# A change to a kernel

A Trainium2 kernel in Tile for eight cores. Each change is traced through the code before it is run; then its result is given, and at the end why.

## The reference

~~~python
import numpy as np
import jax
import jax.numpy as jnp
def _softmax(x, axis=-1):
    return jax.nn.softmax(x, axis=axis)
def _gelu(x):
    return jax.nn.gelu(x, approximate=True)
def _silu(x):
    return jax.nn.silu(x)
def _sigmoid(x):
    return jax.nn.sigmoid(x)
def _layernorm(x, axis=-1, eps=1e-5):
    m = jnp.mean(x, axis=axis, keepdims=True)
    v = jnp.var(x, axis=axis, keepdims=True)
    return (x - m) / jnp.sqrt(v + eps)
def _scatter_add(tgt, idx, src, axis=0):
    return tgt.at[idx].add(src)
def _segment_sum(src, seg, n):
    return jax.ops.segment_sum(src, seg, n)
kernel_name = 'mk_rec_standalone_d1_rec_c916c6'
def setup_float32(seed: int = 0):
    np.random.seed(seed)
    _w = jnp.asarray
    def _rec_inputs():
        import jax
        import jax.numpy as jnp
        _rk = jax.random.key(0)
        r_embedded_features = -0.000611745 + 1.00059 * jax.random.normal(jax.random.fold_in(_rk, 1), (1024, 39, 16), jnp.float32)
        return r_embedded_features
    r_embedded_features = _rec_inputs()
    def _L0_rec_setup():
        import jax, jax.numpy as jnp
        import numpy as np
        B, F0, D = (4096, 39, 16)
        CIN = [128, 128, 128]
        def _cin_layer(X0, Xi, W, b):
            H = W.shape[0]
            F0_, Fi = (X0.shape[1], Xi.shape[1])
            Wr = W.reshape(H, F0_, Fi)
            return jnp.einsum('hjk,bjd,bkd->bhd', Wr, X0, Xi) + b[None, :, None]
        key = jax.random.key(0)
        ks = jax.random.split(key, 4)
        x = jax.random.normal(ks[0], (B, F0, D), dtype=jnp.float32)
        fields = [F0] + CIN
        inp = {'embedded_features': x}
        for i in range(len(CIN)):
            cin = F0 * fields[i]
            cout = fields[i + 1]
            kw = jax.random.fold_in(ks[1], i)
            inp[f'W{i}'] = jax.random.normal(kw, (cout, cin), dtype=jnp.float32) / np.sqrt(cin)
            inp[f'b{i}'] = jnp.zeros((cout,), dtype=jnp.float32)
        return inp
    _L0_rec_all = _L0_rec_setup()
    _L0_rec_in = {k: v for k, v in _L0_rec_all.items() if k in ('W0', 'b0', 'W1', 'b1', 'W2', 'b2', )}
    del _L0_rec_all
    return {
        "r_embedded_features": r_embedded_features,
        "L0_rec_W0": _L0_rec_in["W0"],
        "L0_rec_b0": _L0_rec_in["b0"],
        "L0_rec_W1": _L0_rec_in["W1"],
        "L0_rec_b1": _L0_rec_in["b1"],
        "L0_rec_W2": _L0_rec_in["W2"],
        "L0_rec_b2": _L0_rec_in["b2"],
    }
def reference_float32(r_embedded_features, L0_rec_W0, L0_rec_b0, L0_rec_W1, L0_rec_b1, L0_rec_W2, L0_rec_b2):
    import jax
    import jax.numpy as jnp
    def _L0_rec_ref(embedded_features, W0, b0, W1, b1, W2, b2):
        import jax, jax.numpy as jnp
        import numpy as np
        B, F0, D = (4096, 39, 16)
        CIN = [128, 128, 128]
        def _cin_layer(X0, Xi, W, b):
            H = W.shape[0]
            F0_, Fi = (X0.shape[1], Xi.shape[1])
            Wr = W.reshape(H, F0_, Fi)
            return jnp.einsum('hjk,bjd,bkd->bhd', Wr, X0, Xi) + b[None, :, None]
        X0 = embedded_features
        Ws = [(W0, b0), (W1, b1), (W2, b2)]
        Xi = X0
        res = []
        for W, b in Ws:
            Xi = _cin_layer(X0, Xi, W, b)
            res.append(Xi.sum(axis=2))
        return jnp.concatenate(res, axis=1)
    y = _L0_rec_ref(r_embedded_features, L0_rec_W0, L0_rec_b0, L0_rec_W1, L0_rec_b1, L0_rec_W2, L0_rec_b2)
    return y
_drawn_inputs = setup_float32
def setup_float32(seed=0):
    import zlib
    import numpy as np
    out = dict(_drawn_inputs(seed))
    spreads = {'L0_rec_b0': (0.0, 0.1), 'L0_rec_b1': (0.0, 0.1), 'L0_rec_b2': (0.0, 0.1)}
    factors = {}
    for name, (base, spread) in spreads.items():
        noise = np.random.default_rng([zlib.crc32(name.encode()), seed]).standard_normal(out[name].shape)
        drawn = base * np.exp(spread * noise) if base else spread * noise
        out[name] = jnp.asarray(drawn.astype(out[name].dtype))
    for name, factor in factors.items():
        out[name] = (out[name] * factor).astype(out[name].dtype)
    return out
def setup_inputs():
    return {k: jnp.asarray(v).astype(jnp.bfloat16) for k, v in setup_float32(0).items()}
def reference(**inputs):
    out = reference_float32(**{k: v.astype(jnp.float32) for k, v in inputs.items()})
    return jax.tree.map(lambda v: v.astype(jnp.bfloat16), out)
~~~

## The kernel

This version passes the check below.

~~~python
from contextlib import ExitStack
import concourse.bass as bass
from concourse import mybir
from concourse.masks import make_identity
BF = mybir.dt.bfloat16
F32 = mybir.dt.float32
ACTF = mybir.ActivationFunctionType
MULT = mybir.AluOpType.mult
ADD = mybir.AluOpType.add
ET = mybir.EngineType
AXX = mybir.AxisListType.X
F = 39
D = 16
H = 128
P = 128
NB = [16, 32, 32, 32, 16]
NC = len(NB)
B0 = [sum(NB[:c]) for c in range(NC)]
BL = B0[-1]
PEB = (0, 1, 3, 4)
XR = 59
def input_shard_spec():
    return {"r_embedded_features": (("core_a", "core_b", "hbm"), None, None),
            "L0_rec_W2": (("core_a", "core_b", "hbm"), None)}
def view(ap, dims, off=0, parts=None, p0=0):
    p = ap.ap[0]
    return bass.AP(ap.tensor, ap.offset + p0 * p[0] + off, [[p[0], parts or p[1]]] + [list(x) for x in dims])
def kernel(tc, ins, outs):
    nc = tc.nc
    x0 = ins["r_embedded_features"]
    w0, w1, w2 = (ins["L0_rec_W%d" % i] for i in range(3))
    b0, b1, b2 = (ins["L0_rec_b%d" % i] for i in range(3))
    out = outs[0]
    with (
        tc.tile_pool(name="const", bufs=1) as cst,
        tc.tile_pool(name="zp", bufs=4) as zp,
        tc.tile_pool(name="bp", bufs=2) as bp,
        tc.tile_pool(name="ps", bufs=2, space=bass.MemoryType.PSUM) as ps,
        tc.tile_pool(name="ps1", bufs=1, space=bass.MemoryType.PSUM) as ps1,
        tc.tile_pool(name="dr", bufs=1, space=bass.MemoryType.DRAM) as dr,
        ExitStack() as ms,
    ):
        ms.enter_context(tc.manual_schedule(engines={ET.PE, ET.DVE, ET.Activation, ET.SP, ET.Pool}))
        def ctile(shape, dt, name):
            return cst.tile(shape, dt, name=name)
        wb = ctile([P, 58, F], BF, "wb")
        w1n = bp.tile([P, F * H], BF, name="w1n", tag="wn", bufs=1)
        bb = ctile([P, 3], BF, "bb")
        w0v = w0[:, :].rearrange("h (j k) -> h j k", j=F)
        def load_w1(a, b):
            nc.sync.dma_start(out=w1n[:, a * H:b * H], in_=w1[:, a * H:b * H])
        xt0 = ctile([P, 256], BF, "xt0")
        xt = ctile([F, 2048], BF, "xt")
        xs = dr.tile([XR, 2048], BF, name="xs")
        x0v = x0[:, :, :].rearrange("b j d -> j b d")
        def load_x(dst, r0, r1, ba, bb_):
            nc.sync.dma_start(out=dst[r0:r1, ba * D:bb_ * D].rearrange("p (b d) -> p b d", d=D),
                              in_=x0v[r0 % F:r0 % F + r1 - r0, ba:bb_, :])
        nc.vector.memset(xt0[64:P, :], 0.0)
        load_x(xt0, 0, F, 0, NB[0])
        load_x(xt0, F, 64, 0, NB[0])
        nc.sync.dma_start(out=wb[:, 0:F, :], in_=w0v)
        nc.sync.dma_start(out=wb[:, F:58, :], in_=w0v[:, 0:58 - F, :])
        load_w1(36, 39)
        load_w1(0, 4)
        e1_ = B0[2]
        load_x(xs, 0, F, 0, e1_)
        load_x(xs, F, XR, NB[0], e1_)
        ident = ctile([P, P], BF, "ident")
        make_identity(nc, ident[:])
        load_w1(4, 12)
        for i, b in enumerate((b0, b1, b2)):
            nc.sync.dma_start(out=bb[:, i:i + 1], in_=b[:].unsqueeze(1))
        b1x = ctile([P, H], BF, "b1x")
        b2w = ctile([P, H], BF, "b2w")
        def load_bx(t, bias):
            v = bias[:]
            nc.sync.dma_start(out=t[:], in_=bass.AP(v.tensor, v.offset, [[0, P], [1, H]]))
        load_bx(b1x, b1)
        load_w1(12, 20)
        wz = ctile([P, 512], BF, "wz")
        nc.vector.memset(wz[:], 0.0)
        def warm(k, n=512):
            wp = ps1.tile([P, 512], F32, name="wp", tag="acc1")
            for _ in range(k):
                nc.tensor.matmul(wp[:, 0:n], lhsT=wz[:, 0:P], rhs=wz[:, 0:n], start=True, stop=True)
        warm(5)
        idd = ctile([P, 59], BF, "idd")
        nc.vector.tensor_copy(out=idd[:, 0:F], in_=ident[:, 0:F])
        nc.vector.tensor_copy(out=idd[:, F:59], in_=ident[:, 0:59 - F])
        sel = ctile([P, 8, 3, F], BF, "sel")
        nc.vector.tensor_copy(out=sel[:, 7, :, :], in_=view(ident[:], [[0, 3], [1, F]]))
        nc.vector.tensor_copy(out=sel[:, 0:7, :, :], in_=view(idd[:], [[3, 7], [1, 3], [1, F]]))
        rsel = ctile([P, 4, 4, 32], BF, "rsel")
        mask = ctile([P, 8], F32, "mask")
        mask2 = ctile([P, 2], F32, "mask2")
        xq = ctile([P, 16, 40], BF, "xq")
        e1 = ctile([P, P], BF, "e1")
        e16 = ctile([P, P], BF, "e16")
        bf = ctile([P, 3], F32, "bf")
        b2x = ctile([P, 1], F32, "b2x")
        for r in range(4):
            nc.scalar.copy(out=rsel[:, r, :, :], in_=view(ident[:], [[0, 4], [4, 32]], r))
        nc.gpsimd.memset(xq[:, :, 39:40], 1.0)
        for t, val in ((e1, 1.0), (e16, float(D))):
            nc.gpsimd.memset(t[:], 0.0)
            nc.gpsimd.memset(t[0:1, :], val)
        def small_consts():
            nc.vector.tensor_reduce(out=mask[:], in_=ident[:].rearrange("p (b d) -> p b d", d=D), axis=AXX, op=ADD)
            nc.vector.tensor_reduce(out=mask2[:], in_=mask[:].rearrange("p (q e) -> p e q", e=2), axis=AXX, op=ADD)
            nc.vector.tensor_scalar_mul(out=b2x[:], in0=bf[:, 2:3], scalar1=16.0)
        wa = ctile([P, F, 58], BF, "wa")
        nc.gpsimd.tensor_copy(out=wa[:, :, F:58], in_=wb[:, 0:F, 0:58 - F])
        nc.gpsimd.tensor_copy(out=wa[:, 33:F, 0:F], in_=wb[:, 33:F, :])
        ws = ctile([P, 7, 3, F], BF, "ws")
        w0t = ctile([117, 7, H], BF, "w0t")
        def w0_add(eng, a, b):
            ns = 3 if b < 7 else 2
            eng.tensor_tensor(out=ws[:, a:b, 0:ns, :], in0=view(wa[:], [[3, b - a], [1, ns], [59, F]], 3 * a),
                                    in1=view(wb[:], [[3 * F, b - a], [F, ns], [F + 1, F]], 3 * F * a), op=ADD)
        def w0_tr():
            for a, b in ((0, 4), (4, 7)):
                tpw = ps1.tile([117, b - a, H], BF, name="tpw", tag="res") if a == 0 else \
                    ps.tile([117, b - a, H], BF, name="tpw", tag="t")
                for t in range(a, b):
                    m = 117 if t < 6 else 78
                    nc.tensor.transpose(tpw[0:m, t - a, :], view(ws[:], [[1, m]], t * 117), ident[:])
                if a == 0:
                    nc.scalar.copy(out=w0t[:, 0:4, :], in_=tpw[:])
                else:
                    nc.scalar.copy(out=w0t[:, 4:6, :], in_=tpw[:, 0:2, :])
                    nc.scalar.copy(out=w0t[0:78, 6, :], in_=tpw[0:78, 2, :])
        ar = ctile([117, 2048], BF, "ar")
        xsv = xs[:, :]
        XW = xsv.ap[0][0]
        def xsrc(dims, off):
            return bass.AP(xsv.tensor, xsv.offset + off, [list(x) for x in dims])
        def load_bt(c):
            n, o = NB[c] * D, B0[c] * D
            bt = bp.tile([117, 7, n], BF, name="bt", tag="bt")
            nc.sync.dma_start(out=ar[:, o:o + n], in_=xsrc([[0, 3], [XW, F], [1, n]], o))
            for s in range(3):
                nt = 7 if s < 2 else 6
                nc.sync.dma_start(out=bt[s * F:(s + 1) * F, 0:nt, :], in_=xsrc([[XW, F], [3 * XW, nt], [1, n]], o + s * XW))
            return bt
        def load_xr_nat(c, xr=None):
            n, o = NB[c] * D, B0[c] * D
            xr = xr or bp.tile([P, 12, n], BF, name="xr", tag="xr")
            nc.sync.dma_start(out=xr[:, 9:12, :], in_=xsrc([[0, 128], [XW, 3], [1, n]], o + 36 * XW))
            return xr
        def load_xg(c, xr, g, eng=None):
            n, o = NB[c] * D, B0[c] * D
            (eng or nc.sync).dma_start(out=xr[:, g, :], in_=xsrc([[XW, 4], [0, 32], [1, n]], o + 4 * g * XW))
        def load_xr(c, xr, ga, gb, eng=None):
            n, o = NB[c] * D, B0[c] * D
            for j in range(4):
                (eng or nc.sync).dma_start(out=xr[32 * j:32 * j + 32, ga:gb, :],
                                           in_=xsrc([[0, 32], [4 * XW, gb - ga], [1, n]], o + (4 * ga + j) * XW))
        w1t = ctile([P, F, H], BF, "w1t")
        w2t = ctile([P, F, H], BF, "w2t")
        w2p = ctile([P, 5, H], BF, "w2p")
        w2m = ctile([P, 624], BF, "w2m")
        def w2_load():
            v = w2[:, :]
            nc.sync.dma_start(out=w2p[0:112, :, :], in_=bass.AP(v.tensor, v.offset, [[640, 7], [F * H, 16], [1, 640]]))
            nc.sync.dma_start(out=w2p[112:128, 0:4, :], in_=w2[:, 35 * H:39 * H])
        def w2_share():
            tpw = ps.tile([P, 624], BF, name="tpw3", tag="t")
            for b in range(5):
                m = 128 if b < 4 else 112
                nc.tensor.transpose(tpw[:, b * 128:b * 128 + m], w2p[0:m, b, :], ident[0:m, 0:m])
            nc.scalar.copy(out=w2m[:], in_=tpw[:])
            return gather(w2m[:], 624, "w2g")
        def w2_place(w2g, b):
            na = 8 if b < 4 else 7
            nc.scalar.copy(out=view(w2t[:], [[5 * H, na], [16, 8], [1, 16]], b * H),
                           in_=view(w2g[:], [[16, na], [624, 8], [1, 16]], b * 128))
        def prep_w(dst, i0, srcs, eng=0, defer=None):
            for q in range(0, len(srcs), 8):
                n = min(8, len(srcs) - q)
                tpw = ps.tile([P, 8, H], BF, name="tpw2", tag="t")
                for i in range(n):
                    nc.tensor.transpose(tpw[:, i, :], srcs[q + i], ident[:])
                if defer is not None:
                    defer.append(lambda tpw=tpw, q=q, n=n: (nc.vector.tensor_copy if eng else nc.scalar.copy)(
                        out=dst[:, i0 + q:i0 + q + n, :], in_=tpw[:, 0:n, :]))
                elif eng:
                    nc.vector.tensor_copy(out=dst[:, i0 + q:i0 + q + n, :], in_=tpw[:, 0:n, :])
                else:
                    nc.scalar.copy(out=dst[:, i0 + q:i0 + q + n, :], in_=tpw[:, 0:n, :])
        def w1g(g):
            return [view(w1n[:], [[4, 128]], 4 * g * H + r) for r in range(4)]
        x1 = ctile([P, 2048], BF, "x1")
        def l1_mm(acc, z, m, a, b, last=6):
            for t in range(a, b):
                nc.tensor.matmul(acc[:], lhsT=w0t[0:m, t, :], rhs=z[0:m, t - a, :], start=(t == 0), stop=(t == last))
        def rep_x1(c):
            n, o = NB[c] * D, B0[c] * D
            xk = bp.tile([P, 4, n], BF, name="xk", tag="xk")
            for r in range(4):
                rp = ps.tile([P, n], F32, name="rp", tag="g" if r < 2 else "t")
                nc.tensor.matmul(rp[:], lhsT=view(rsel[:], [[1, 128]], r * 128), rhs=x1[:, o:o + n], start=True, stop=True)
                nc.scalar.copy(out=xk[:, r, :], in_=rp[:])
            return xk
        def x1_evac(c, acc):
            n, o = NB[c] * D, B0[c] * D
            nc.scalar.activation(out=x1[:, o:o + n], in_=acc[:], func=ACTF.Identity, bias=bf[:, 0:1])
        nps = []
        xq_evac = []
        def l1_first():
            n = NB[0] * D
            ap_ = ps.tile([117, n], F32, name="selp", tag="g")
            nc.tensor.matmul(ap_[:], lhsT=view(sel[:], [[1, 117]], 7 * 117), rhs=xt0[:], start=True, stop=True)
            nc.scalar.copy(out=ar[:, 0:n], in_=ap_[:])
            nc.scalar.copy(out=wa[:, 0:33, 0:F], in_=wb[:, 0:33, :])
            for g in range(3):
                load_xg(0, xr[0], g)
            load_w1(20, 28)
            zs = []
            bqs = []
            for q in range(4):
                a, b = 2 * q, min(2 * q + 2, 7)
                m = 117 if b < 7 else 78
                bq = ps.tile([117, 2, n], F32, name="selp", tag=("acc2", "g")[q % 2])
                for t in range(a, b):
                    nc.tensor.matmul(bq[0:m, t - a, :], lhsT=view(sel[:], [[1, m]], t * 117), rhs=xt0[:],
                                     start=True, stop=True)
                bqs.append((bq, m, a, b))
            for q in (0, 1, 3, 2):
                bq, m, a, b = bqs[q]
                if q == 2:
                    nc.vector.memset(view(wb[:], [[F + 1, F]]), 0.0)
                    w0_add(nc.vector, 0, 4)
                    w0_add(nc.vector, 4, 6)
                    w0_add(nc.vector, 6, 7)
                    load_xr(0, xr[0], 3, 9, nc.gpsimd)
                z = ctile([117, 2, n], BF, "z0%d" % q)
                nc.vector.tensor_tensor(out=z[0:m, 0:b - a, :], in0=bq[0:m, 0:b - a, :],
                                        in1=view(ar[:], [[0, b - a], [1, n]], 0, parts=m), op=MULT)
                zs.append((z, m, a, b))
            warm(3)
            prep_w(w1t, 36, [view(w1n[:], [[1, 128]], j * H) for j in (36, 37, 38)])
            late = []
            prep_w(w1t, 0, w1g(0), 1, late)
            w0_tr()
            nc.vector.tensor_copy(out=bf[:], in_=bb[:])
            late.pop()()
            np0 = ps.tile([P, 2, n], F32, name="np0", tag="acc2")
            for i in range(2):
                nc.tensor.matmul(np0[:, i, :], lhsT=view(ident[:], [[0, 128]], 36 + i),
                                 rhs=xt0[:], start=True, stop=True)
            acc = ps1.tile([P, n], F32, name="acc1", tag="acc1")
            for z, m, a, b in zs:
                l1_mm(acc, z, m, a, b, 5)
            x1_evac(0, acc)
            np1 = ps.tile([P, n], F32, name="np1", tag="t")
            nc.tensor.matmul(np1[:], lhsT=view(ident[:], [[0, 128]], 38), rhs=xt0[:], start=True, stop=True)
            prep_w(w1t, 4, w1g(1) + w1g(2), 0, late)
            zn = zp.tile([P, 3, n], BF, name="zs", tag="zs", bufs=4)
            nc.vector.tensor_tensor(out=zn[:, 0:2, :], in0=np0[:], in1=view(x1[:], [[0, 2], [1, n]], 0), op=MULT)
            nc.vector.tensor_tensor(out=zn[:, 2, :], in0=np1[:], in1=x1[:, 0:n], op=MULT)
            xk = bp.tile([P, 4, n], BF, name="xk", tag="xk")
            for h in range(2):
                rp = ps.tile([P, 2, n], F32, name="rp", tag="g")
                for r in range(2):
                    nc.tensor.matmul(rp[:, r, :], lhsT=view(rsel[:], [[1, 128]], (2 * h + r) * 128), rhs=x1[:, 0:n],
                                     start=True, stop=True)
                nc.scalar.copy(out=xk[:, 2 * h:2 * h + 2, :], in_=rp[:])
            late.pop()()
            nps.append(zn)
            return xk
        def l1_z(c, bt, a, b, eng, tag):
            n, o = NB[c] * D, B0[c] * D
            m = 117 if b < 7 else 78
            z = zp.tile([P, b - a, n], BF, name="zl", **tag)
            eng.tensor_tensor(out=z[0:m, :, :], in0=bt[0:m, a:b, :],
                              in1=view(ar[:], [[0, b - a], [1, n]], o, parts=m), op=MULT)
            return z
        def layer1(c, bt, mid=None, z7=None):
            n, o = NB[c] * D, B0[c] * D
            acc = ps1.tile([P, n], F32, name="acc1", tag="acc1")
            for a, b in ((0, 2), (2, 4), (4, 6), (6, 7)) if c == 1 else ((0, 3), (3, 6), (6, 7)):
                m = 117 if b < 7 else 78
                z = z7 if b == 7 and z7 else l1_z(c, bt, a, b, nc.vector, dict(tag="z"))
                l1_mm(acc, z, m, a, b)
            x1_evac(c, acc)
            if c == 1:
                return None
            xd = dr.tile([P, n], BF, name="xd%d" % c)
            nc.sync.dma_start(out=xd[:, :], in_=x1[:, o:o + n])
            if mid:
                mid()
            xk = bp.tile([P, 4, n], BF, name="xk", tag="xk")
            xdv = xd[:, :]
            nc.sync.dma_start(out=xk[:], in_=bass.AP(xdv.tensor, xdv.offset, [[0, 4], [4 * n, 32], [1, 4 * n]]))
            return xk
        x2t = ctile([P, 16, P], BF, "x2t")
        G = ctile([P, 40, P], BF, "G")
        G4 = ctile([P, 40, NB[-1]], BF, "G4")
        def l2_acc(c):
            n, ng = NB[c] * D, NB[c] // 8
            if c == NC - 1:
                accs = [ps.tile([P, H], F32, name="acc2", tag="acc2")[:], ps1.tile([P, H], F32, name="acc2b", tag="acc1")[:]]
                for a in accs:
                    nc.tensor.matmul(a, lhsT=e1[:], rhs=b1x[:], start=True, stop=False)
                return accs
            acc = ps.tile([P, n], F32, name="acc2", tag="acc2")
            if c in PEB:
                nc.tensor.matmul(acc[:], lhsT=e1[:], rhs=view(b1x[:], [[0, ng], [1, H]]), start=True, stop=False)
            return [acc[:, i * H:(i + 1) * H] for i in range(ng)] + [acc[:]]
        def l2_mm(c, acc, k, z, stop, groups=None):
            ng = NB[c] // 8
            for i in groups or range(ng):
                nc.tensor.matmul(acc[i], lhsT=z[:, i * H:(i + 1) * H], rhs=w1t[:, k, :],
                                 start=(c not in PEB and i == 0 and k == 36),
                                 stop=stop and (i == ng - 1 or c == NC - 1))
        def nat_z(c, xr, eng):
            n, o = NB[c] * D, B0[c] * D
            if eng is nc.vector:
                z = zp.tile([P, 3, n], BF, name="zs", tag="zs", bufs=4)
                eng.tensor_tensor(out=z[:], in0=xr[:, 9:12, :], in1=view(x1[:], [[0, 3], [1, n]], o), op=MULT)
            else:
                z = zp.tile([P, 3, n], BF, name="nz", tag="nz", bufs=1)
                for i in range(3):
                    eng.tensor_tensor(out=z[:, i, :], in0=xr[:, 9 + i, :], in1=x1[:, o:o + n], op=MULT)
            return z
        def l2_nat(c, acc, z):
            for i in range(3):
                l2_mm(c, acc, 36 + i, z[:, i, :], False)
        def l2_unit(c, acc, xr, xk, r, ga, gb, last=False):
            n = NB[c] * D
            z = zp.tile([P, gb - ga, n], BF, name="z", tag="z")
            nc.vector.tensor_tensor(out=z[:], in0=xr[:, ga:gb, :], in1=view(xk[:], [[0, gb - ga], [1, n]], r * n), op=MULT)
            if last and c == NC - 1:
                for i in range(NB[c] // 8):
                    for g in range(ga, gb):
                        l2_mm(c, acc, 4 * g + r, z[:, g - ga, :], g == gb - 1, [i])
            else:
                for g in range(ga, gb):
                    l2_mm(c, acc, 4 * g + r, z[:, g - ga, :], last and g == gb - 1)
        def l2_gz(c, xr, xk, g):
            n = NB[c] * D
            z = zp.tile([P, 4, n], BF, name="zs", tag="zs", bufs=4)
            nc.vector.tensor_tensor(out=z[:], in0=xk[:], in1=view(xr[:], [[0, 4], [1, n]], g * n), op=MULT)
            return z
        def l2_g(c, acc, xr, xk, g, last=False, z=None):
            if z is None:
                z = l2_gz(c, xr, xk, g)
            for r in range(4):
                l2_mm(c, acc, 4 * g + r, z[:, r, :], last and r == 3)
        def l2_end(c, acc):
            t0 = B0[c] // 8
            if c not in PEB:
                nt = NB[c] // 8
                raw = zp.tile([P, nt, H], F32, name="raw", tag="raw", bufs=1)
                nc.scalar.copy(out=raw[:], in_=acc[-1].rearrange("p (t k) -> p t k", k=H))
                nc.gpsimd.tensor_tensor(out=x2t[:, t0:t0 + nt, :], in0=raw[:], in1=view(b1x[:], [[0, nt], [1, H]]), op=ADD)
            elif c < NC - 1:
                nc.scalar.copy(out=x2t[:, t0:t0 + NB[c] // 8, :], in_=acc[-1])
            else:
                for i in range(NB[c] // 8):
                    nc.scalar.copy(out=x2t[:, t0 + i, :], in_=acc[i])
        bd = ctile([P, 16, 2, 40], BF, "bd")
        def prep_bd_x():
            tpx = ps1.tile([P, 16, 40], BF, name="tpx", tag="res")
            for t in range(16):
                nc.tensor.transpose(tpx[:, t, 0:F], xt[0:F, t * 128:(t + 1) * 128], ident[0:F, 0:F])
            return lambda: nc.scalar.copy(out=xq[:, :, 0:F], in_=tpx[:, :, 0:F])
        def prep_bd(a, b_):
            for b in range(a, b_):
                nc.scalar.activation(out=bd[:, :, b, :], in_=xq[:], func=ACTF.Copy, scale=mask2[:, b:b + 1])
        def gram_g(c):
            nt, t0 = NB[c] // 8, B0[c] // 8
            gps = [ps.tile([P, nt, 2, 40], F32, name="gp", tag=("g", "t")[i % 2]) for i in range(4)]
            for t in range(nt):
                for i in range(4):
                    nc.tensor.matmul(gps[i][:, t, :, :], lhsT=x2t[32 * i:32 * i + 32, t0 + t, :],
                                     rhs=bd[32 * i:32 * i + 32, t0 + t, :, :], start=True, stop=True)
            for i in range(4):
                dst = view(G[:], [[8, nt], [1, 2], [P, 40]], B0[c] + 2 * i)
                if c == NC - 1:
                    dst = view(G4[:], [[8, nt], [1, 2], [NB[c], 40]], 2 * i)
                if c == NC - 1 and i % 2 == 1 or c == NC - 2 and i == 3:
                    pend.append((dst, gps[i]))
                else:
                    nc.scalar.copy(out=dst, in_=gps[i][:])
        pend = []
        def flush():
            for dst, gp in pend:
                nc.vector.tensor_copy(out=dst, in_=gp[:])
            pend.clear()
        r0s = ctile([P, P], BF, "r0s")
        r0t = ctile([P, 48, D - 2], F32, "r0t")
        def r0_sum(a, b):
            v = x1[:, a * D:b * D].rearrange("p (b d) -> p b d", d=D)
            w = D // 2
            while w:
                t = r0s[:, a:b].unsqueeze(2) if w == 1 else r0t[:, 0:b - a, D - 2 * w:D - w]
                nc.gpsimd.tensor_tensor(out=t, in0=v[:, :, 0:w], in1=v[:, :, w:2 * w], op=ADD)
                v, w = t, w // 2
        def gather(src, w, name):
            every = ctile([src.shape[0], 8, w], BF, name)
            with tc.collective(replica_groups=[list(range(8))], shared_outs=[every[:]], sems=1) as cc:
                (recv,) = cc.sems
                inc = cc.remote_dma_broadcast_einops(every[:], src, remote_sem=recv, repeat="R p f -> S p R f")
                cc.wait_inc(recv, inc, acquire=[every[:]])
            return every
        outv = out[:, :].rearrange("(r b) h -> b r h", r=8)
        xr = {0: bp.tile([P, 12, NB[0] * D], BF, name="xr", tag="xr")}
        xk = {0: l1_first()}
        bt = load_bt(1)
        load_w1(28, 36)
        xr[1] = bp.tile([P, 12, NB[1] * D], BF, name="xr", tag="xr")
        load_x(xs, 0, F, e1_, B0[3])
        load_x(xs, F, XR, e1_, B0[3])
        load_xr(1, xr[1], 0, 6)
        load_xr(1, xr[1], 6, 9)
        load_xr_nat(1, xr[1])
        acc = l2_acc(0)
        for i in range(3):
            l2_mm(0, acc, 36 + i, nps[0][:, i, :], False)
        prep_w(w1t, 12, w1g(3) + w1g(4))
        l2_g(0, acc, xr[0], xk[0], 0)
        l2_g(0, acc, xr[0], xk[0], 1)
        l2_g(0, acc, xr[0], xk[0], 2)
        l2_g(0, acc, xr[0], xk[0], 3)
        prep_w(w1t, 20, w1g(5) + w1g(6))
        l2_g(0, acc, xr[0], xk[0], 4)
        prep_w(w1t, 28, w1g(7) + w1g(8))
        z5 = l2_gz(0, xr[0], xk[0], 5)
        layer1(1, bt)
        bts = {2: load_bt(2)}
        load_x(xs, 0, F, B0[3], P)
        load_x(xs, F, XR, B0[3], P)
        l2_g(0, acc, xr[0], xk[0], 5, z=z5)
        l2_g(0, acc, xr[0], xk[0], 6)
        xk[1] = rep_x1(1)
        l2_g(0, acc, xr[0], xk[0], 7)
        l2_g(0, acc, xr[0], xk[0], 8, True)
        small_consts()
        l2_end(0, acc)
        prev = acc
        nc.scalar.dma_start(out=xt[:], in_=xs[0:F, :])
        nc.gpsimd.memset(G[:, :, BL:P], 0.0)
        for c in range(1, NC):
            acc = l2_acc(c)
            def unit(u):
                if c <= 2 or c == 3 and u == 0:
                    l2_unit(c, acc, xr[c], xk[c], u, 0, 5)
                    l2_unit(c, acc, xr[c], xk[c], u, 5, 9, u == 3)
                else:
                    l2_unit(c, acc, xr[c], xk[c], u, 0, 9, u == 3)
            if c == NC - 1:
                rb = ctile([P, 2, H], BF, "rb")
            elif c == 1:
                nz1 = nat_z(c, xr[c], nc.gpsimd)
            if c + 1 < NC:
                z7 = l1_z(c + 1, bts[c + 1], 6, 7, nc.gpsimd, dict(tag="z7", bufs=1))
            if c > 1:
                if c - 1 not in PEB:
                    l2_end(c - 1, prev)
                l2_nat(c, acc, nz)
            if c + 1 < NC:
                xr[c + 1] = load_xr_nat(c + 1)
                load_xr(c + 1, xr[c + 1], 0, 9)
            def mid():
                if c + 2 < NC:
                    bts[c + 2] = load_bt(c + 2)
            if c == 1:
                for ga in (0, 3, 6):
                    l2_unit(c, acc, xr[c], xk[c], 0, ga, ga + 3)
                l2_unit(c, acc, xr[c], xk[c], 1, 0, 3)
                l2_unit(c, acc, xr[c], xk[c], 1, 3, 6)
            if c + 1 < NC:
                xk[c + 1] = layer1(c + 1, bts[c + 1], mid, z7)
                if c == 1:
                    w2_load()
                    load_bx(b2w, b2)
            if c + 1 < NC:
                r0_sum(B0[c] if c > 1 else 0, B0[c + 1])
                nz = nat_z(c + 1, xr[c + 1], nc.gpsimd)
                if c == 3:
                    r0_sum(BL, P)
            if c > 1:
                unit(0)
                if c - 1 in PEB:
                    l2_end(c - 1, prev)
            if c == 1:
                l2_nat(c, acc, nz1)
                l2_unit(c, acc, xr[c], xk[c], 1, 6, 9)
            if c > 1:
                gram_g(c - 1)
                unit(1)
            flush()
            if c == 2:
                pass
            if c == 3:
                pass
            if c == NC - 1:
                r0p = ps.tile([P, H], BF, name="r0p", tag="g")
                nc.tensor.transpose(r0p[:], r0s[:], ident[:])
                r0 = ctile([P, H], BF, "r0")
                nc.scalar.copy(out=r0[:], in_=r0p[:])
                ea = gather(r0[:], H, "ea")
                nc.sync.dma_start(out=outv[:, :, 0:H], in_=ea[:])
                r2p = ps1.tile([P, 2, H], F32, name="r2p", tag="res")
                nc.tensor.matmul(r2p[:, 0, :], lhsT=G[:, 39, :], rhs=ident[:], start=True, stop=True)
                nc.tensor.matmul(r2p[:, 1, :], lhsT=e16[:], rhs=b2w[:], start=True, stop=False)
                def r2_mm(a, b):
                    for j in range(a, b):
                        nc.tensor.matmul(r2p[:, 1, :], lhsT=G[:, j, :], rhs=w2t[:, j, :], start=False, stop=(j == F - 1))
                r2_mm(0, F)
                nc.scalar.copy(out=rb[0:BL], in_=r2p[0:BL])
                eb = gather(rb[0:BL].rearrange("p l h -> p (l h)"), 2 * H, "eb")
                nc.sync.dma_start(out=outv[0:BL, :, H:3 * H], in_=eb[0:BL, :, :])
            unit(2)
            if c == 1:
                prep_bd_x()()
                prep_bd(0, 2)
            if c == NC - 2:
                for b in range(5):
                    w2_place(w2g, b)
            if c < NC - 1:
                unit(3)
                if c == 1:
                    gram_g(0)
                if c == 2:
                    w2g = w2_share()
            else:
                l2_unit(c, acc, xr[c], xk[c], 3, 0, 9, True)
                l2_end(c, acc)
            prev = acc
        nc.scalar.dma_start(out=xt[:], in_=xs[0:F, :])
        nc.gpsimd.memset(G[:, :, BL:P], 0.0)
        c = NC - 1
        gram_g(c)
        flush()
        nb = NB[c]
        rp = ps.tile([P, nb], F32, name="rl", tag="acc2")
        for j in range(F):
            nc.tensor.matmul(rp[:], lhsT=w2t[:, j, :], rhs=G4[:, j, :], start=(j == 0), stop=(j == F - 1))
        rc = ctile([P, nb], BF, "rc")
        nc.scalar.activation(out=rc[:], in_=rp[:], func=ACTF.Identity, bias=b2x[:])
        fp = ps.tile([nb, 2, H], BF, name="fp", tag="t")
        nc.tensor.transpose(fp[:, 0, :], G4[:, 39, :], ident[:])
        nc.tensor.transpose(fp[:, 1, :], rc[:], ident[:])
        rl = ctile([nb, 2, H], BF, "rl2")
        nc.scalar.copy(out=rl[:], in_=fp[:])
        ec = gather(rl[:].rearrange("p l h -> p (l h)"), 2 * H, "ec")
        nc.sync.dma_start(out=outv[BL:P, :, H:3 * H], in_=ec[:])
~~~

## The check

Each version is built for the chip and then run in the instruction-level simulator with its race detector on. The run must end, and the outputs must be finite and agree with the reference within bounds. A version can fail by a data race, a semaphore race, a deadlock, NaN or inf, wrong values, a read of memory that it has not written, or a refusal by the build. The simulator fills memory that was never written with NaN and refuses most reads of bytes that still belong to an earlier tile. Tile gives a tile its slot at its first write; tiles of one tag take their slots in the order in which the code first writes them, while other ready work may be reordered; a deadlock over slots is found when the kernel is built. The race detector takes semaphore waits and drains, with what follows from them, as order. Queue order serves between TensorE's matmuls and transposes, except in the row-tile case below; on another engine it does not order a compute instruction's write after an earlier compute instruction's read, whatever the distance. It also counts as data races, when nothing orders them, two engines on one PSUM bank and 32-partition quadrant, reads included; two matmuls from different row tiles of one tiling mode into one bank and quadrant; and two Pool instructions in which different Q7 cores both read or both write the same 16 partitions, the cores being counted from each operand's start partition. A wait on an engine's compute instruction covers its earlier compute instructions. Most reads of SBUF or PSUM bytes last written under another tensor's name are refused, padding included.

## Change 1, to the kernel above

~~~diff
--- before.py
+++ after.py
@@ -50,7 +50,6 @@
         def load_w1(a, b):
             nc.sync.dma_start(out=w1n[:, a * H:b * H], in_=w1[:, a * H:b * H])
         xt0 = ctile([P, 256], BF, "xt0")
-        xt = ctile([F, 2048], BF, "xt")
         xs = dr.tile([XR, 2048], BF, name="xs")
         x0v = x0[:, :, :].rearrange("b j d -> j b d")
         def load_x(dst, r0, r1, ba, bb_):
@@ -94,14 +93,13 @@
         rsel = ctile([P, 4, 4, 32], BF, "rsel")
         mask = ctile([P, 8], F32, "mask")
         mask2 = ctile([P, 2], F32, "mask2")
-        xq = ctile([P, 16, 40], BF, "xq")
+        xq = ctile([P, 16, 48], BF, "xq")
         e1 = ctile([P, P], BF, "e1")
         e16 = ctile([P, P], BF, "e16")
         bf = ctile([P, 3], F32, "bf")
         b2x = ctile([P, 1], F32, "b2x")
         for r in range(4):
             nc.scalar.copy(out=rsel[:, r, :, :], in_=view(ident[:], [[0, 4], [4, 32]], r))
-        nc.gpsimd.memset(xq[:, :, 39:40], 1.0)
         for t, val in ((e1, 1.0), (e16, float(D))):
             nc.gpsimd.memset(t[:], 0.0)
             nc.gpsimd.memset(t[0:1, :], val)
@@ -206,7 +204,6 @@
             n, o = NB[c] * D, B0[c] * D
             nc.scalar.activation(out=x1[:, o:o + n], in_=acc[:], func=ACTF.Identity, bias=bf[:, 0:1])
         nps = []
-        xq_evac = []
         def l1_first():
             n = NB[0] * D
             ap_ = ps.tile([117, n], F32, name="selp", tag="g")
@@ -361,14 +358,9 @@
                 for i in range(NB[c] // 8):
                     nc.scalar.copy(out=x2t[:, t0 + i, :], in_=acc[i])
         bd = ctile([P, 16, 2, 40], BF, "bd")
-        def prep_bd_x():
-            tpx = ps1.tile([P, 16, 40], BF, name="tpx", tag="res")
-            for t in range(16):
-                nc.tensor.transpose(tpx[:, t, 0:F], xt[0:F, t * 128:(t + 1) * 128], ident[0:F, 0:F])
-            return lambda: nc.scalar.copy(out=xq[:, :, 0:F], in_=tpx[:, :, 0:F])
         def prep_bd(a, b_):
             for b in range(a, b_):
-                nc.scalar.activation(out=bd[:, :, b, :], in_=xq[:], func=ACTF.Copy, scale=mask2[:, b:b + 1])
+                nc.scalar.activation(out=bd[:, :, b, :], in_=xq[:, :, 0:40], func=ACTF.Copy, scale=mask2[:, b:b + 1])
         def gram_g(c):
             nt, t0 = NB[c] // 8, B0[c] // 8
             gps = [ps.tile([P, nt, 2, 40], F32, name="gp", tag=("g", "t")[i % 2]) for i in range(4)]
@@ -440,7 +432,7 @@
         small_consts()
         l2_end(0, acc)
         prev = acc
-        nc.scalar.dma_start(out=xt[:], in_=xs[0:F, :])
+        nc.scalar.dma_start_transpose(out=xq[:], in_=xs[0:48, :])
         nc.gpsimd.memset(G[:, :, BL:P], 0.0)
         for c in range(1, NC):
             acc = l2_acc(c)
@@ -515,7 +507,7 @@
                 nc.sync.dma_start(out=outv[0:BL, :, H:3 * H], in_=eb[0:BL, :, :])
             unit(2)
             if c == 1:
-                prep_bd_x()()
+                nc.gpsimd.memset(xq[:, :, 39:40], 1.0)
                 prep_bd(0, 2)
             if c == NC - 2:
                 for b in range(5):
@@ -530,7 +522,7 @@
                 l2_unit(c, acc, xr[c], xk[c], 3, 0, 9, True)
                 l2_end(c, acc)
             prev = acc
-        nc.scalar.dma_start(out=xt[:], in_=xs[0:F, :])
+        nc.scalar.dma_start_transpose(out=xq[:], in_=xs[0:48, :])
         nc.gpsimd.memset(G[:, :, BL:P], 0.0)
         c = NC - 1
         gram_g(c)
~~~

### Trace

1. Hunks in order.
 - `xt` ([39, 2048] bf16) is removed.
 - `xq` grows from [P,16,40] to [P,16,48], and the early `nc.gpsimd.memset(xq[:, :, 39:40], 1.0)` is removed.
 - The unused list `xq_evac` is removed.
 - `prep_bd_x` is removed: 16 PE transposes into PSUM tile `tpx` (pool `ps1`, tag `res`) and one ScalarE copy into `xq`.
 - `prep_bd` now reads `xq[:, :, 0:40]`.
 - Both loads of `xt` become `nc.scalar.dma_start_transpose(out=xq[:], in_=xs[0:48, :])`, one before the loop and one after it.
 - At c == 1, `prep_bd_x()()` becomes the Pool memset of column 39.

2. Space. `xt` took 4096 bytes per partition. `xq` goes from 16·40·2 = 1280 to 16·48·2 = 1536 bytes. The total falls by 3840 bytes, so space is no issue.

3. Tag `res` in `ps1`. Its users were `tpw` (first half of `w0_tr`), `tpx` and `r2p`, with bufs=1. Now `tpw` is followed directly by `r2p`. The copy `nc.scalar.copy(out=w0t[:, 0:4, :], in_=tpw[:])` is the last reader of `tpw` and comes long before `r2p` is first written at c == 4. One link leaves the chain and none is added. The copy into `xq`, which depended on `tpx`, is gone with it.

4. Is the transpose legal for its queue and operands? It is issued from ScalarE, hence HWDGE, which the Trainium skill's DMA page requires for the plain transpose. The dtype is bf16, two bytes. The source has 48 rows, a multiple of 16. The destination is SBUF. Each inner run of `xq` is 48·2 = 96 bytes, a multiple of 32. The widening from 40 to 48 fits these rules; 39 or 40 rows would not. The output is three-dimensional, [128, 16, 48], against an input of [48, 2048]; the natural meaning is `xq[p, t, j] = xs[j, 128t + p]`, matching the removed `transpose(tpx[:, t, 0:F], xt[0:F, t*128:(t+1)*128])`. Whether the builder takes this split of the free axis is not shown by a printed line, so no refusal can be derived here.

5. Who writes `xs[0:48, :]`? `xs` is [59, 2048], 16 columns per batch element. B0 = [0, 16, 48, 80, 112], and `e1_ = B0[2]` = 48. The writers are:
 - `load_x(xs, 0, F, 0, e1_)`: rows 0–38, columns 0–767.
 - `load_x(xs, F, XR, NB[0], e1_)`: rows 39–58, batches 16–47, columns 256–767.
 - `load_x(xs, 0, F, e1_, B0[3])` and `load_x(xs, F, XR, e1_, B0[3])`: rows 0–58, columns 768–1279.
 - `load_x(xs, 0, F, B0[3], P)` and `load_x(xs, F, XR, B0[3], P)`: rows 0–58, columns 1280–2047.

 Rows 0–38 are complete. Rows 39–58 start at column 256 and nothing writes their columns 0–255. All six writers precede the first transpose in the code.

6. Does the new read touch that hole? The removed load read `xs[0:F, :]`, 39 rows, all written. The new one reads `xs[0:48, :]`. Rows 39–47, columns 0–255 are 9·256 = 2304 elements that no instruction writes, and they land in `xq[:, 0:2, 39:48]`. Blocks t = 2 to 15 use columns 256 and up and are fully written.

7. Do the other readers of `xs` cover the hole, which would make it harmless already? `load_bt(c)` runs for c ≥ 1 only, at columns from 256; its rows reach 38 + 18 + 1 = 57. For c = 0, `load_xg` and `load_xr(0, xr[0], 3, 9, nc.gpsimd)` read rows up to 4·8 + 3 = 35. `load_xr_nat` reads rows 36–38, and is not called for c = 0. The hole had no reader before; layer 1 of block 0 uses `xt0` through selection matmuls instead.

8. Does the bad data reach an output? `nc.gpsimd.memset(xq[:, :, 39:40], 1.0)` overwrites column 39 after the transpose, a write after write on tracked bytes that Tile orders. `prep_bd` reads `xq[:, :, 0:40]`. Columns 40–47 of blocks 0 and 1 therefore hold the unwritten fill and are never read by a compute engine. `bd` is finite and correct, so wrong output is not the consequence. The read itself remains: the DMA takes never-written DRAM bytes as its source, and the check names that as a failure whether or not the values are used later.

9. Order around `xq` otherwise. The first transpose, the memset and the two activations of `prep_bd(0, 2)` are linked by data, so Tile places the waits. The memset runs on Pool into SBUF, which is legal. `mask2` is written by `small_consts()` before. `gram_g(0)` at c == 1 reads `bd` after `prep_bd`. The second transpose writes `xq` after its last reader; Tile tracks that hazard, and no one reads `xq` again.

10. Transposes against remote traffic. The Trainium skill's hang page warns of crossbar transposes in flight together with remote writes. Four gathers exist: `w2g` at c == 2, `ea` and `eb` at c == 4, and `ec` at the end. The second transpose stands between `eb` and `ec`. Tile serialises transposes against remote-DMA sends, so a core does not send while it transposes, and a cycle of cores needs both on each. Waiting for its own sends to finish asks nothing of a later instruction, so no wait cycle follows. Both transposes are issued from ScalarE, so they form one stream.

11. Weighing. Space, tag `res`, the ordering on `xq` and the remote traffic close. The hole in `xs`, rows 39–47 by columns 0–255, is read on every schedule by the first transpose, before any later point could fail. Two uncertainties remain: the builder could refuse the three-dimensional transposed destination, or the simulator could carry the NaN fill through a DMA without complaint, in which case the bytes die in columns 40–47 and the version would pass. The forecast is a refused read of memory never written, at the first `dma_start_transpose`.

Verdict before the run: it reads memory that it has not written, or goes out of bounds (chance of passing: 20 in 100).

### Result

The version produced NaN or inf.

~~~text
concourse.bass_interp.WorkerFailure: Worker process crashed during simulation: 1 (exit code 1), 2 (exit code 1), 3 (exit code 1), 4 (exit code 1), 5 (exit code 1), 6 (exit code 1), 7 (exit code 1), 8 (exit code 1)
Worker 1 raised bass_rust.NonfiniteError: xs_117 has 2304 nan elements, 2.34375%
(The other workers' errors are in this exception's `raised`, and on stderr.)
~~~

## Trying a fix

Step 6 of the trace found this fault: the 2304 nan elements of `xs_117` are rows 39–47 by columns 0–255, 9·256, and 2304 of the 48·2048 elements read by `dma_start_transpose` is 2.34375%. The load of rows 39–58 must start at batch 0.

~~~diff
--- before.py
+++ after.py
@@ -65,5 +65,5 @@
         e1_ = B0[2]
         load_x(xs, 0, F, 0, e1_)
-        load_x(xs, F, XR, NB[0], e1_)
+        load_x(xs, F, XR, 0, e1_)
         ident = ctile([P, P], BF, "ident")
         make_identity(nc, ident[:])
~~~

With batch 0 as its start, the load fills rows 39–58, columns 0–767, so all 48 rows read by both transposes are written and finite. SBUF space is unchanged; the load grows from 20·32 to 20·48 runs of 16 elements. The remaining risk is hidden behind the first fault: the layout that the transpose gives to `xq[p, t, j]`, or its order against the gathers. Both look sound, so a pass is likely. Chance of passing: 84 in 100.

The patched version passed the check.

The pass confirms that the nonfinite operand was the only fault the check finds, and that the transpose's layout gives right values; the patched version was not run on a chip. It cures the fault with no wait added in the code. "must start at batch 0" is too strong: any earlier writer of rows 39–47, columns 0–255 serves. Of what it adds, rows 48–58, 11·256 = 2816 elements, are never read.

## Why change 1 failed

The rule that decides the case comes from the check's description and the message: the simulator fills unwritten memory with NaN, and a DMA's source operand in DRAM, read as bf16, that holds such bytes fails as nonfinite, whether or not its values are used later.

In the passing kernel the row bound `0:F` kept the load of `xt` out of the hole.

On a chip only the checker objects: the stray values land in `xq[:, 0:2, 39:48]`, column 39 is rewritten by `nc.gpsimd.memset(xq[:, :, 39:40], 1.0)`, and `prep_bd` reads only `xq[:, :, 0:40]`.

The trace in hindsight. The cause was reached, in steps 5 and 6. Step 11 is false in "a refused read of memory never written": the check reported "2304 nan elements" in `xs_117`, a nonfinite operand. The other numbers recount, among them the 3840 bytes saved and row 57 as the highest that `load_bt` reads.

The result settles both doubts of step 11. The build accepted the three-dimensional destination, and the NaN fill was not carried through in silence. Step 4 left the builder's view of that shape open, as no printed line decides it. The patched version's pass also shows the simulator's check raising no fault over the column order or the gathers beside the transposes.

To carry over. When the range of a read is widened, as here to meet a transpose's multiple of 16 rows, check that everything added to the range is written before the read. An operand check can fail on bytes that no later instruction uses.
